# A change to a kernel

A Trainium2 kernel in raw Bass. Each change is traced through the code before it is run; then its result is given, and at the end why.

## The inputs

From the reference program:

~~~python
kernel_name = 'mk_vit_tower_d4_tok_img768_r4_b3973d'
~~~

The reference program's inputs, by name, type and shape:

~~~text
x: float32 [16, 3, 96, 96]
L0_tok_W: float32 [192, 768]
L0_tok_b: float32 [192]
L0_tok_pos: float32 [1, 36, 192]
L0_attn_W_attn: float32 [192, 576]
L0_attn_b_attn: float32 [576]
L0_attn_W_proj: float32 [192, 192]
L0_attn_b_proj: float32 [192]
L0_ffn_router_w: float32 [192, 8]
L0_ffn_router_b: float32 [8]
L0_ffn_w1: float32 [8, 192, 512]
L0_ffn_w2: float32 [8, 192, 512]
L0_ffn_w3: float32 [8, 512, 192]
L1_attn_qkv_w: float32 [576, 192]
L1_attn_proj_w: float32 [192, 192]
L1_attn_proj_b: float32 [192]
L1_ffn_qkv_w: float32 [192, 2304]
L1_ffn_qkv_b: float32 [2304]
L1_ffn_q_norm_w: float32 [64]
L1_ffn_q_norm_b: float32 [64]
L1_ffn_k_norm_w: float32 [64]
L1_ffn_k_norm_b: float32 [64]
L1_ffn_wg_w: float32 [192, 10]
L1_ffn_wg0_w: float32 [192, 2]
L1_ffn_wg1_w: float32 [192, 2]
L1_ffn_proj_w: float32 [768, 192]
L1_ffn_proj_b: float32 [192]
L2_attn_gamma: float32 [192]
L2_attn_beta: float32 [192]
L2_attn_w_qkv: float32 [192, 2304]
L2_attn_w_out: float32 [768, 192]
L2_attn_b_out: float32 [192]
L2_ffn_w_router: float32 [8, 192]
L2_ffn_expert_bias: float32 [8]
L2_ffn_Wg: float32 [8, 384, 192]
L2_ffn_Wu: float32 [8, 384, 192]
L2_ffn_Wd: float32 [8, 192, 384]
L2_ffn_sg: float32 [384, 192]
L2_ffn_su: float32 [384, 192]
L2_ffn_sd: float32 [192, 384]
L3_attn_Wq: float32 [192, 192]
L3_attn_bq: float32 [192]
L3_attn_Wk: float32 [192, 192]
L3_attn_bk: float32 [192]
L3_attn_Wv: float32 [192, 192]
L3_attn_bv: float32 [192]
L3_attn_Wo: float32 [192, 192]
L3_attn_bo: float32 [192]
L3_ffn_router_w: float32 [16, 192]
L3_ffn_w1: float32 [192, 3072]
L3_ffn_w2: float32 [3072, 192]
~~~

## The kernel

This version passes the check below. Parts that the changes do not touch are left out, as marked.

~~~python
from contextlib import ExitStack
import numpy as np
import concourse.bass as bass
from concourse import mybir
ALU = mybir.AluOpType
ACT = mybir.ActivationFunctionType
F32 = mybir.dt.float32
BF16 = mybir.dt.bfloat16
X = mybir.AxisListType.X
B, N, C = 16, 36, 192
NC_ = 2
CR = (128, C - 128)
CB = (CR[0], CR[1] + 1)
TP = 96
NG = B * N // TP
TAU = 3
HB = 8
HN = HB * N
NB = N // TAU
TOKF = 768 // 128
VW = 64
EPS = 1e-5
FEPS = float(np.finfo(np.float32).eps)
class Attn:
    def __init__(self, name, heads_of_group, dim, slot, stride, token_major, rope=False, qk_norm=False,
                 mask=None, gated=False, double_ln=False):
        self.name, self.hg, self.dim, self.slot, self.stride = name, heads_of_group, dim, slot, stride
        self.ng = 12 // heads_of_group
        self.fq = heads_of_group * dim
        self.fv = heads_of_group * slot
        self.rows = heads_of_group * stride
        self.tm, self.rope, self.qk_norm = token_major, rope, qk_norm
        self.mask, self.gated, self.double_ln = mask, gated, double_ln
        self.v0 = self.ng * 2 * self.fq
        self.width = self.v0 + self.ng * self.fv
# ... lines 36 to 42 stand in the diff
        return u % self.ng, u // self.ng
class Moe:
    def __init__(self, name, slots, chunks, up, act, experts, topk, owner, lag):
        self.name, self.slots, self.chunks, self.up, self.act = name, slots, chunks, up, act
        self.experts, self.topk, self.owner, self.lag = experts, topk, owner, lag
        self.gated = {"l0f": 7, "l2f": 11, "l3f": 17}[name]
        self.rings = 1 if name == "l0f" else 2
        self.bank = 0 if up else 2
        self.per = chunks * 2
        self.units = slots * self.per
# ... lines 53 to 73 left out
        u, before = self.at(i), self.at(i - 1) if i else 0
        return i == 0 or (self.expert(u), self.unit(u)[1]) != (self.expert(before), self.unit(before)[1])
A0 = Attn("l0a", 3, 16, 32, N, True, rope=True, mask="causal")
# ... lines 77 to 79 left out
ATTNS = [A0, A1, A2, A3]
# ... lines 81 to 84 left out
MOES = [M0, M2, M3]
A0.then, A1.then, A2.then, A3.then = M0, None, M2, M3
UNIT0 = {a.name: sum(x.units for x in ATTNS[:i]) for i, a in enumerate(ATTNS)}
TM0 = {A0.name: 0, A1.name: A0.units}
# ... lines 89 to 94 left out
RING = 2
PARTS = 9
# ... lines 97 to 100 left out
PADDED = [A0, A1, A3]
# ... lines 102 to 106 left out
CONSTS = ["ident", "posb", "bias0", "mh", "rope", "masks", "bias", "gb", "qn", "ebias", "wr0", "wr1", "wr2", "wr3", "sel"]
# ... lines 108 to 126 left out
def bass_vit_tower(nc, t, out):
    with ExitStack() as ctx:
# ... lines 129 to 132 left out
        PS = ctx.enter_context(nc.psum_tensor("PS", [128, 8, 512], F32))
        PSF = PS[:, :, :].rearrange("p b n -> p (b n)")
# ... lines 135 to 139 left out
        H = sb("H", [TP, NG, C])
        XN = sb("XN", [TP, NG, 256])
        XT = sb("XT", [128, NC_, B * N])
        ACC = sb("ACC", [128, NG, C])
# ... lines 144 to 152 left out
        cst = sb("cst", [128, 128])
        mh = sb("mh", [128, 6])
        nhalf = sb("nhalf", [128, 16])
        tri = sb("tri", [128, 16, 16])
        rope = sb("rope", [TP, 2, TAU, 96])
# ... lines 158 to 161 left out
        qn = sb("qn", [128, 4])
        qs = sb("qs", [128, 4])
# ... lines 164 to 173 left out
        RD = [sb(f"RD{r}", [128, 4 * C]) for r in range(RING)]
        ACCB = MIX[0:TP, 4 * HN:4 * HN + NG * C // 2].bitcast(BF16).rearrange("p (g f) -> p g f", g=NG)
        SG = [MIX[:, r * HN:(r + 1) * HN] for r in range(2)]
        T2 = ACC[0:TP, 0:4, :].rearrange("p g f -> p (g f)")
        sm = sb("sm", [128, 4, HB])
        ssq = sb("ssq", [TP, 3, 12])
# ... lines 180 to 191 left out
        DW = [sb("DW0", [128, 4, 2 * C], F32R)]
# ... lines 193 to 195 left out
        with ExitStack() as place:
            def sb1(name, shape, dt=F32):
                return place.enter_context(nc.sbuf_tensor(name, shape, dt))
            QB = [sb1(f"QB{r}", [128, HB, 128]) for r in range(2)]
            KS = [sb1(f"KS{r}", [128, HN]) for r in range(2)]
            VS = sb1("VS", [128, HB, 768])
            ES = [sb1(f"ES{r}", [128, HN]) for r in range(2)]
            PN = [sb1(f"PN{r}", [128, HB, VW]) for r in range(2)]
            PT = [sb1(f"PT{r}", [128, 512]) for r in range(2)]
            TX = [sb1(f"TX{r}", [TP, TAU * 256]) for r in range(2)]
# ... lines 206 to 211 left out
        def weight(m, e, j):
            if m is M2:
                flat = wqkv["l1f"][:, :, :].rearrange("p c f -> p (c f)")
            elif e < 6:
# ... lines 216 to 219 left out
        def picks(m, e):
            c = e if m.experts == 8 else 8 + e
            return selr[:, c:c + 1].to_broadcast([128, 128])
# ... lines 223 to 226 left out
        WL.append(sb("WL1", [128, NC_, WG_], F32R))
        DW.append(sb("DW1", [128, 4, 2 * C], F32R))
        AH = [sb(f"AH{r}", [128, HN], F32R) for r in range(PARTS)]
        AL = [sb(f"AL{r}", [128, HN], F32R) for r in range(PARTS)]
        S = {n: sem(n) for n in (
            "in_first", "in_const", "gu_in0", "gu_in1", "dn_in0", "dn_in1", "out_written", "h_out",
            "centred", "patch_summed", "pads",
            "ln_stats", "ln_rstd", "ln_normed", "ln_turned", "xt0_ready", "xt1_ready", "xv0_ready", "xv1_ready",
            "x_high", "x1_high", "x1_low", "x_split",
            "tm_ready", "tm_square", "tm_taken", "tm_sum", "tm_rstd", "tm_done", "qk_ready", "q_sb", "q1_sb", "k_sb", "v_ready", "v_sb",
            "s_ready", "s_taken", "e_ready", "p_sb", "pt_ready", "pt_sb", "o_ready", "o_sb", "y_ready",
            "bias_added", "y_taken", "qk_pads",
            "logits", "gates_made", "gates_in", "r_shift", "r_tanh", "r_half", "r_square", "r_exp",
            "g_ready", "sg_ready", "a_ready", "am_ready", "ah_hi", "ah_lo", "w3_done",
            "gu_hi", "gu_lo", "dn_hi", "dn_lo",
            "comb_made", "ct_ready", "ct_sb", "cb_ready", "cb_sb0", "cb_sb1", "f_sb", "ysum_ready",
            "grid_ready", "grid_sb", "grid_s", "grid_e", "grid_o", "grid_turned", "grid_osb",
            "dve_step", "pool_step",
        )}
# ... lines 246 to 252 left out
        FIRST = CONSTS.index("bias0") + 1
        consts = [(dst[tuple(slice(None) for _ in dst.shape)], t[n]) for dst, n in zip(
            [cst, posb, bias[:, 0, :], mh, rope, masks, bias[:, 1:, :], gb, qn, ebias, *wr, sel], CONSTS)]
        def xt_copy(copy, c, j, grid):
            k, cols = CR[c], slice(HN * j, HN * (j + 1))
            if grid:
                for tau in range(TAU):
                    o = XT[0:k, c, cols].rearrange("k (s b m t) -> k t b s m", s=3, b=HB, t=TAU)[:, tau]
                    i = PS[0:k, 4 + 2 * j + c, tau * TP:(tau + 1) * TP].rearrange("k (b s m) -> k b s m", b=HB, s=3)
# ... lines 262 to 268 left out
        def xv_half(c, j, rows):
            return XV[0:rows, c, :].rearrange("k (b n) -> k b n", b=B)[:, HB * j:HB * (j + 1), 0:N]
        def grid_product(j):
            qkv = GQ.rearrange("p (j k f) -> p j k f", j=2, k=3)
            prod = OT[0:TP, 0:9 * C] if j == 0 else VS[0:TP, :, :].rearrange("p i f -> p (i f)")[:, 0:9 * C]
            return (prod, qkv[:, j, :, 0:C].unsqueeze(2).to_broadcast([TP, 3, 3, C]),
                    qkv[:, j, :, C:2 * C].unsqueeze(1).to_broadcast([TP, 3, 3, C]))
        def q_views(a, u, h):
            q = QB[u % 2][0:a.fq, :, h * a.stride:h * a.stride + N]
            if a.tm:
                return (q.rearrange("f b (n t) -> f b n t", t=TAU),
                        PS[0:a.fq, 0, 0:HN].rearrange("f (t b n) -> f b n t", t=TAU, b=HB))
            return q, PS[0:a.fq, 0, 0:HN].rearrange("f (b n) -> f b n", b=HB)
        block = ctx.enter_context(nc.Block())
        def tile(ap2, j, tau, width=TP):
            return ap2[:, HN * j + tau:HN * (j + 1):TAU]
        @block.sync
        def _(sp):
# ... lines 287 to 289 left out
            def qkv(a):
                for c in range(NC_):
                    sp.dma_start(wqkv[a.name][0:CB[c], c, :], t[f"wqkv_{a.name}_{c}"]).then_inc(in_att[a.name], 16)
# ... lines 293 to 315 left out
            for c in range(NC_):
                sp.dma_start(wg[0:CB[c], c, :], t[f"wg_{c}"]).then_inc(in_att["grid"], 16)
# ... lines 318 to 327 left out
            for hh in range(2):
                for par in range(2):
                    sp.dma_start(GH[N * hh:N * (hh + 1), par], GP[VW * par:VW * par + N, hh]).then_inc(S["gates_in"], 16)
            sp.wait_ge(S["v_ready"], V0["l2a"])
            sp.wait_ge(S["tm_ready"], TM0["l1f"] + A1.units)
# ... lines 333 to 349 left out
        def _(pe):
            mm, tr = nc.tensor.matmul, nc.tensor.transpose
# ... lines 352 to 369 left out
            def router(i, e, stage, j):
                wait_xt(stage, j)
                if j == 0:
                    pe.wait_ge(S["x_split"], 2 * MOES.index(STAGES[stage][1]) + 1)
# ... lines 374 to 379 left out
            def moe(m, stage):
                u0, mi = MU0[m.name], MOES.index(m)
# ... lines 382 to 426 left out
                def down(i):
                    u = m.at(i)
                    s, j, ch = m.unit(u)
                    I = u0 + i
# ... lines 431 to 436 left out
                    W, hi, lo = DW[s % RING][:, ch], AH[I % PARTS][:, :], AL[I % PARTS][:, :]
# ... lines 438 to 443 left out
                    mm(FB(j, 1), both, lo, start=False, stop=final).then_inc(S["w3_done"], 1)
                def by_tokens(j):
                    f1, f2 = summed(m, j, 0), summed(m, j, 1)
# ... lines 447 to 475 left out
            def attention(a, stage):
                u0 = UNIT0[a.name]
                W, P2 = wqkv[a.name], wp[a.name]
                def gate_logits():
                    wait_xv(a, 1)
                    for i in range(HB):
                        for c in range(NC_):
                            last = mm(PS[:, 0, i * GRP:(i + 1) * GRP], XV[0:CB[c], c, 2 * i * VW:2 * (i + 1) * VW],
                                      wr[1][0:CB[c], c, :], start=(c == 0), stop=(c == NC_ - 1))
                    last.then_inc(S["logits"], 1)
                def token_major(u):
                    g, j = a.unit(u)
                    if u >= 1:
                        if a.qk_norm:
                            pe.wait_ge(S["tm_taken"], u)
                        else:
                            pe.wait_ge(S["tm_done"], TM0[a.name] + u)
                    if g == 0:
                        wait_xt(stage, j)
                    for tau in range(TAU):
                        for c in range(NC_):
                            last = mm(PSF[0:TP, 1024 + tau * 2 * a.fq:1024 + (tau + 1) * 2 * a.fq],
                                      tile(XT[0:CB[c], c, 0:B * N], j, tau),
                                      W[0:CB[c], c, g * 2 * a.fq:(g + 1) * 2 * a.fq],
                                      start=(c == 0), stop=(c == NC_ - 1))
                    last.then_inc(S["tm_ready"], 1)
                def qk(u):
                    g, j = a.unit(u)
                    U = u0 + u
                    if a.tm:
                        pe.wait_ge(S["tm_done"], TM0[a.name] + u + 1)
                    if a.gated and u == 0:
                        pe.wait_ge(S["r_shift"], 2)
# ... lines 509 to 523 stand in the diff
                                last = tr(PS[0:a.fq, k, tau * TP:(tau + 1) * TP],
                                          TX[u % 2][:, (2 * tau + k) * a.fq:(2 * tau + k + 1) * a.fq],
                                          cst[0:TP, 0:TP])
                        else:
                            for c in range(NC_):
                                off = (2 * g + k) * a.fq
                                last = mm(PS[0:a.fq, k, 0:HN].rearrange("f (b n) -> f b n", b=HB), W[0:CB[c], c, off:off + a.fq],
                                          xv_half(c, j, CB[c]), start=(c == 0), stop=(c == NC_ - 1))
                    last.then_inc(S["qk_ready"], 1)
                def values(j, p):
                    pair, part = 4 * j + p // a.vparts, p % a.vparts
                    wait_xv(a, j)
                    if p >= 2:
                        pe.wait_ge(S["v_sb"], V0[a.name] + j * a.vpieces + p - 1)
                    for c in range(NC_):
                        last = mm(PS[:, 4 + 2 * j + p % 2, 0:384], XV[0:CB[c], c, 2 * pair * VW:2 * (pair + 1) * VW],
                                  W[0:CB[c], c, a.v0 + 384 * part:a.v0 + 384 * (part + 1)],
                                  start=(c == 0), stop=(c == NC_ - 1))
                    last.then_inc(S["v_ready"], 1)
                def scores(u):
# ... lines 544 to 550 stand in the diff
                    if u >= 1:
                        pe.wait_ge(S["s_taken"], U)
                    for i in range(HB // 2 if a.paired else 0):
                        last = mm(PS[0:a.rows, 5, 2 * i * N:2 * (i + 1) * N], QB[u % 2][0:VW + a.fq, i, 0:a.rows],
                                  KS[u % 2][0:VW + a.fq, 2 * i * N:2 * (i + 1) * N], start=True, stop=True)
                    for b in range(0 if a.paired else HB):
                        last = mm(PS[0:a.rows, 5, b * N:(b + 1) * N], QB[u % 2][0:a.fq, b, 0:a.rows],
                                  KS[u % 2][0:a.fq, b * N:(b + 1) * N], start=True, stop=True)
                    last.then_inc(S["s_ready"], 1)
                def turn_probs(u):
                    U = u0 + u
# ... lines 562 to 564 left out
                    for i in range(HB // 2):
                        last = tr(PS[:, 4, i * 128:i * 128 + a.rows], PN[u % 2][0:a.rows, 2 * i:2 * i + 2, :],
                                  cst[0:a.rows, 0:a.rows])
                    last.then_inc(S["pt_ready"], 1)
                def mix(u):
                    U = u0 + u
                    pe.wait_ge(S["pt_sb"], U + 1)
                    if u == 0:
                        pe.wait_ge(S["v_sb"], V0[a.name] + 2 * a.vpieces)
# ... lines 574 to 576 left out
                    for b in range(HB):
                        i, r = b // 2, VW * (b % 2)
                        for h in range(a.hg):
                            last = mm(OB[a.slot * h:a.slot * (h + 1), b % 2, i * N:(i + 1) * N],
# ... lines 581 to 584 left out
                def output(tiles, groups):
                    for t6 in tiles:
                        for g in groups:
                            last = mm(Y(t6), tile(OT[0:a.fv, g * B * N:(g + 1) * B * N], t6 // TAU, t6 % TAU), P2[:, g, :],
# ... lines 589 to 592 left out
                pe.wait_ge(S["in_const"], 16 * (len(consts) - FIRST))
                if a.gated:
                    pe.wait_ge(S["centred"], 1)
                for i in range(a.units + lag + 4):
# ... lines 597 to 615 left out
                    if i == a.first_out:
                        pe.wait_ge(S["o_sb"], u0 + a.ng)
                        if a.qk_norm:
                            pe.wait_ge(S["tm_taken"], a.units)
                        elif a.tm:
                            pe.wait_ge(S["tm_done"], TM0[a.name] + a.units)
                        output(range(TAU), range(a.ng)).then_inc(S["y_ready"], 1)
                    late = i - lag - a.units
                    if late == 2:
                        pe.wait_ge(S["o_sb"], u0 + a.units - 2)
# ... lines 626 to 628 left out
                pe.wait_ge(S["s_taken"], u0 + a.units)
                turn(stage + 1, 0)
                pe.wait_ge(S["o_sb"], u0 + a.units)
# ... lines 632 to 675 left out
            pe.wait_ge(S["in_first"], 16 * FIRST)
# ... lines 677 to 685 left out
        def _(act):
            activation = nc.scalar.activation
            def evac_xt(k, kind, a, j):
# ... lines 689 to 695 left out
                if kind == "attn":
                    copy(xv_half(0, j, 128).rearrange("k b (m t) -> k t b m", t=TAU),
                         PS[:, 4 + 2 * j, 0:HN].rearrange("k (t b m) -> k t b m", t=TAU, b=HB)).then_inc(S["xv0_ready"], 1)
# ... lines 699 to 710 left out
            def up_high(m, s, part):
# ... lines 712 to 716 left out
                activation(WH[r][:, part, 0:m.width], RG[r][:, part, 0:m.width], ACT.Copy).then_inc(S["gu_hi"], 1)
            def down_high(m, s):
# ... lines 719 to 722 left out
                activation(DW[r][:, 0:m.chunks, 0:C], RD[r][:, 0:m.chunks * C].rearrange("p (k f) -> p k f", f=C),
                           ACT.Copy).then_inc(S["dn_hi"], 1)
            def moe(m, k):
                u0, mi = MU0[m.name], MOES.index(m)
                def gate(u):
# ... lines 728 to 733 left out
                    else:
                        if u >= 12 * m.rings:
                            act.wait_ge(S["ah_lo"], u0 + m.place(u - 12 * m.rings) + 1)
                        activation(af(m, u), PS[:, m.bank + u % 2, 0:HN], m.act).then_inc(S["a_ready"], 1)
                def high(i):
# ... lines 739 to 741 left out
                    else:
                        act.wait_ge(S["a_ready"], u0 + u + 1)
                    if I >= PARTS:
                        act.wait_ge(S["w3_done"], I - PARTS + 1)
                    activation(AH[I % PARTS][:, :], af(m, u), ACT.Copy).then_inc(S["ah_hi"], 1)
                def weights_turned():
                    act.wait_ge(S["ct_ready"], mi + 1)
                    e2 = 2 * m.experts
                    activation(CT[0:e2, :].rearrange("p (j n) -> p j n", j=2), PS[0:e2, 4:7:2, 0:HN],
                               ACT.Copy).then_inc(S["ct_sb"], 1)
                def spread(e):
                    act.wait_ge(S["cb_ready"], 16 * mi + 2 * e + 1)
                    activation(weight(m, e, 0), PS[:, 6, 0:HN], ACT.Copy).then_inc(cb_sb[0], 1)
# ... lines 755 to 778 left out
                for j in range(2):
                    act.wait_ge(S["w3_done"], u0 + m.half_end(j))
                    for part in range(2):
                        activation(summed(m, j, part), FB(j, part), ACT.Copy).then_inc(S["f_sb"], 1)
            def router_tanh(i, w):
                act.wait_ge(S["r_shift"], i + 1)
                activation(rl[0:TP, 1, 0:w], rl[0:TP, 0, 0:w], ACT.Tanh, scale=1.0 / 16).then_inc(S["r_tanh"], 1)
            def router_squares(i, w):
# ... lines 787 to 789 left out
                activation(x, x, ACT.Square, bias=nhalf[0:TP, 0:1]).then_inc(S["r_square"], 1)
                act.wait_ge(S["r_square"], n + 1)
                activation(x, x, ACT.Square, scale=4.0).then_inc(S["r_square"], 1)
# ... lines 793 to 797 left out
            def attention(a, stage):
                u0 = UNIT0[a.name]
                def keys(u):
                    U = u0 + u
                    act.wait_ge(S["qk_ready"], U + 1)
                    if U >= 2:
                        act.wait_ge(S["s_ready"], U - 1)
                    if a.tm:
                        o = KS[u % 2][0:a.fq, :].rearrange("f (p t) -> f t p", t=TAU)
                        i = PS[0:a.fq, 1, 0:HN].rearrange("f (t p) -> f t p", t=TAU)
                    else:
# ... lines 809 to 825 stand in the diff
                        activation(o, i, ACT.Copy).then_inc(S["k_sb"], 1)
                def queries(u):
                    U = u0 + u
                    if u == 0:
                        act.wait_ge(S["pads"], PADDED.index(a) + 1)
# ... lines 831 to 841 stand in the diff
                    o = 384 * (p % a.vparts)
                    activation(VS[:, 4 * j + p // a.vparts, o:o + 384], PS[:, 4 + 2 * j + p % 2, 0:384],
                               ACT.Copy).then_inc(S["v_sb"], 1)
                def exps(u):
                    U = u0 + u
# ... lines 847 to 849 left out
                def probs_turned(u):
                    U = u0 + u
# ... lines 852 to 855 left out
                    activation(view(PT[u % 2][:, :]), view(PS[:, 4, :]), ACT.Copy).then_inc(S["pt_sb"], 1)
                def outs(u):
                    U = u0 + u
# ... lines 859 to 861 left out
                    activation(OT[0:a.fv, o:o + HN].rearrange("f (i r n) -> f r i n", i=4, r=2),
                               OB[0:a.fv, :, :].rearrange("f r (i n) -> f r i n", i=4), ACT.Copy).then_inc(S["o_sb"], 1)
                def square(u):
                    n = u + 1
                    act.wait_ge(S["tm_ready"], TM0[a.name] + n)
                    if u >= 1:
                        act.wait_ge(S["tm_sum"], u)
                    activation(T2[:, :], PSF[0:TP, 1024:1024 + TAU * 256], ACT.Square).then_inc(S["tm_square"], 1)
                    act.wait_ge(S["qk_ready"], u0 + u - 1)
                    activation(TX[u % 2][:, :], PSF[0:TP, 1024:1024 + TAU * 256], ACT.Copy).then_inc(S["tm_taken"], 1)
                lag = 1 if a.tm else 0
                for i in range(a.units + lag + 4):
                    if a.qk_norm and i < a.units:
                        square(i)
                    if i == 0:
                        for p in range(a.vpieces):
# ... lines 878 to 880 left out
                            if a.gated and p == 7:
                                router_exp(1, HB * GRP, 128)
                    for p in pieces(a, i):
                        vals(1, p)
                    if 0 <= i - lag < a.units:
                        keys(i - lag)
                        if a.tm:
# ... lines 888 to 893 left out
                        outs(i - lag - 4)
                    if a.then and 4 <= i < 6:
                        up_high(a.then, 0, i - 4)
                    if a.then and i == 6:
                        down_high(a.then, 0)
# ... lines 899 to 908 stand in the diff
                e = sg1[:, 1, 0:108]
                activation(e, e, ACT.Exp, scale=0.25).then_inc(S["grid_e"], 1)
            def grid_attention(stage):
                for i in range(0, NG):
                    if i == 3:
                        evac_xt(stage, "grid", None, 1)
                    act.wait_ge(S["grid_ready"], i + 1)
                    activation(GQ[:, i * 576:(i + 1) * 576].rearrange("p (n w) -> p n w", n=2),
                               PS[0:TP, 2 * (i % 2):2 * (i % 2) + 2, 0:288], ACT.Copy).then_inc(S["grid_sb"], 1)
                    if i == NG - 2:
                        exponential(0)
                for j in range(2):
                    for g in range(TAU * j, TAU * (j + 1)):
                        act.wait_ge(S["grid_turned"], g + 1)
                        activation(GT[:, 3 * g * TP:3 * (g + 1) * TP], PS[0:64, 4 + g % 2, 0:3 * TP],
                                   ACT.Copy).then_inc(S["grid_osb"], 1)
                    if j == 0:
                        exponential(1)
            for n, (dst, src) in enumerate(consts):
                nc.scalar.dma_start(dst, src).then_inc(S["in_first" if n < FIRST else "in_const"], 16)
            y = 0
            for i, (kind, arg) in enumerate(STAGES):
                if kind == "moe":
                    moe(arg, i)
                    continue
                y += 1
                if arg is A3:
                    clear_pairs()
                evac_xt(i, kind, arg, 0)
                if kind == "attn":
                    act.wait_ge(S["in_const"], 16 * (len(consts) - FIRST))
                    attention(arg, i)
                    continue
                grid_attention(i)
        @block.vector
        def _(dve):
            V = nc.vector
            count = [0]
            def link(ins):
                count[0] += 1
                ins.then_inc(S["dve_step"], 1)
                dve.wait_ge(S["dve_step"], count[0])
            def statistics(n, src, j):
# ... lines 952 to 958 left out
                V.tensor_scalar(var[:, TAU * j:TAU * (j + 1)], mv[:, TAU * j:TAU * (j + 1), 1], EPS, None,
                                ALU.add).then_inc(S["ln_stats"], 1)
            def normalised(n, src, j):
                dve.wait_ge(S["ln_rstd"], n + 1)
                for g in range(TAU * j, TAU * (j + 1)):
                    last = V.tensor_scalar(XN[:, g, 0:C], src[:, g, 0:C], mv[:, g, 0:1], rstd[:, g:g + 1],
                                           ALU.subtract, ALU.mult)
                return last
            def evac_xt(k, kind, a, j):
                def copy(o, i):
                    if kind == "attn" and a.double_ln:
                        return V.tensor_scalar(o, i, gb[0:64, 1:2], gb[0:64, 3:4], ALU.mult, ALU.add)
# ... lines 971 to 973 left out
                if kind == "attn":
                    dve.wait_ge(S["xt1_ready"], 2 * k + j + 1)
                    V.tensor_copy(xv_half(1, j, CB[1]), XT[0:CB[1], 1, HN * j:HN * (j + 1)].rearrange("k (b n) -> k b n", b=HB)
                                  ).then_inc(S["xv1_ready"], 1)
            def layer_norm(k, j, parts=(0, 1, 2)):
# ... lines 979 to 986 left out
                        statistics(n, H, j)
                if double and 1 in parts:
                    link(normalised(n, H, j))
                n, src = (n + 1, XN) if double else (n, H)
                if 1 in parts:
# ... lines 992 to 1002 stand in the diff
                r = s % RING
                dve.wait_ge(S["gu_hi"], 2 * slot_index(m, s) + part + 1)
                V.tensor_tensor(WL[r][:, part, 0:m.width], RG[r][:, part, 0:m.width],
                                WH[r][:, part, 0:m.width].bitcast(F32), ALU.subtract).then_inc(S["gu_lo"], 1)
            def down_low(m, s):
                r = s % RING
                dve.wait_ge(S["dn_hi"], slot_index(m, s) + 1)
                raw, W = RD[r][:, 0:m.chunks * C].rearrange("p (k f) -> p k f", f=C), DW[r][:, 0:m.chunks, :]
                V.tensor_tensor(W[:, :, 256:384], raw[:, :, 0:128], W[:, :, 0:128].bitcast(F32), ALU.subtract)
                V.tensor_tensor(W[:, :, C:256], raw[:, :, 128:C], W[:, :, 128:C].bitcast(F32),
                                ALU.subtract).then_inc(S["dn_lo"], 1)
            def split_x(m, j):
                mi, cols = MOES.index(m), slice(HN * j, HN * (j + 1))
# ... lines 1016 to 1021 left out
            def softmax(rows, w, parts, logits, add=None):
                G = w[0]
                view = lambda k, o, n: rl[0:rows, k, 0:G * w[1]].rearrange("p (g e) -> p g e", g=G)[:, :, o:o + n]
                for n_, (o, n) in enumerate(parts):
                    link(V.tensor_reduce(rs[0:rows, n_, 0:G], logits[:, :, o:o + n], X, ALU.max))
                    last = V.tensor_tensor(view(0, o, n), logits[:, :, o:o + n],
                                           rs[0:rows, n_, 0:G].unsqueeze(2).to_broadcast([rows, G, n]), ALU.subtract)
                return last, view
            def normalise(rows, w, parts, view, r):
                dve.wait_ge(S["r_exp"], r + 1)
                G = w[0]
                for n_, (o, n) in enumerate(parts):
                    link(V.tensor_reduce(rs[0:rows, n_, 0:G], view(1, o, n), X, ALU.add))
                    link(V.reciprocal(rs[0:rows, n_, 0:G], rs[0:rows, n_, 0:G]))
                    link(V.tensor_tensor(view(2, o, n), view(1, o, n),
                                         rs[0:rows, n_, 0:G].unsqueeze(2).to_broadcast([rows, G, n]), ALU.mult))
            def top_mask(dst, sel, rows, G, E, k):
# ... lines 1039 to 1120 left out
            def moe(m, k):
                u0, mi = MU0[m.name], MOES.index(m)
                def product(u):
                    U = u0 + u
                    dve.wait_ge(S["sg_ready"], SG0[m.name] + u + 1)
                    if u >= 12 * m.rings:
                        dve.wait_ge(S["ah_lo"], u0 + m.place(u - 12 * m.rings) + 1)
                    V.tensor_tensor(af(m, u), SG[u % 2][:, :], PS[:, 2 + u % 2, 0:HN], ALU.mult).then_inc(S["a_ready"], 1)
                def weigh(i):
                    u = m.at(i)
                    dve.wait_ge(S["a_ready"], u0 + u + 1)
                    dve.wait_ge(S["cb_ready"], 16 * mi + m.run(i) + 1)
                    V.tensor_tensor(af(m, u), af(m, u), PS[:, m.run(i) % 2, 0:HN], ALU.mult).then_inc(S["am_ready"], 1)
# ... lines 1134 to 1180 left out
            def stream(k, j):
# ... lines 1182 to 1190 left out
                elif kind == "moe":
                    dve.wait_ge(S["ysum_ready"], 2 * MOES.index(a) + j + 1)
# ... lines 1193 to 1208 left out
                else:
# ... lines 1210 to 1213 left out
                    V.tensor_tensor(flat, PS[0:TP, 2 - 2 * j, 0:2 * C], flat, ALU.add)
                    last = V.tensor_tensor(H[:, g + 2, :], Y(g + 2), H[:, g + 2, :], ALU.add)
# ... lines 1216 to 1220 left out
            def gates(a):
                dve.wait_ge(S["logits"], 2)
                logits = PS[:, 0, 0:HB * GRP].rearrange("p (g e) -> p g e", g=HB)
                parts = [(0, 10), (10, 2), (12, 2)]
                last, view = softmax(128, (HB, GRP), parts, logits)
                last.then_inc(S["r_shift"], 1)
                normalise(128, (HB, GRP), parts, view, 1)
                p, m10 = view(2, 0, 10), view(3, 0, 10)
                top_mask(m10, p, 128, HB, 10, 2)
                link(V.tensor_tensor(m10, m10, p, ALU.mult))
                tot = rs[:, 0, 0:HB]
                link(V.tensor_reduce(tot, m10, X, ALU.add))
# ... lines 1233 to 1235 left out
                link(V.tensor_scalar(w0, w0, 4.0, None, ALU.mult))
                link(V.tensor_tensor(tot, tot, view(2, 10, 2)[:, :, 1], ALU.mult))
                link(V.tensor_tensor(m10, m10, tot.unsqueeze(2).to_broadcast([128, HB, 10]), ALU.mult))
                sh = view(2, 12, 2)
                link(V.tensor_tensor(sh, sh, w0[:, :, 0:1].to_broadcast([128, HB, 2]), ALU.mult))
                for hh in range(2):
                    V.tensor_copy(GP[:, hh, 0, :], sh[:, :, hh])
                    last = V.tensor_copy(GP[:, hh, 1:6, :].rearrange("p g b -> p b g"), m10[:, :, hh:10:2])
# ... lines 1244 to 1270 stand in the diff
                    V.tensor_scalar(ssq[:, 1, :], ssq[:, 0, :], 1.0 / 64, EPS, ALU.mult, ALU.add).then_inc(S["tm_sum"], 1)
# ... lines 1272 to 1285 stand in the diff
                    last.then_inc(S["q_sb"], 1)
                def shift(u):
                    U = u0 + u
                    dve.wait_ge(S["s_ready"], U + 1)
                    if U >= 2:
                        dve.wait_ge(S["p_sb"], U - 1)
                    s = PS[0:a.rows, 5, 0:HN].rearrange("p (b k) -> p b k", b=HB)
                    e = ES[u % 2][0:a.rows, :].rearrange("p (b k) -> p b k", b=HB)
                    mx = sm[0:a.rows, 0, :]
                    if a.mask:
                        mk = masks[:, 0 if a.mask == "causal" else 1, :]
                        link(V.tensor_tensor(e, s, mk.unsqueeze(1).to_broadcast([a.rows, HB, N]), ALU.add))
                        s = e
                    link(V.tensor_reduce(mx, s, X, ALU.max))
                    V.tensor_tensor(e, s, mx.unsqueeze(2).to_broadcast([a.rows, HB, N]),
                                    ALU.subtract).then_inc(S["s_taken"], 1)
                def norm(u):
                    U = u0 + u
                    dve.wait_ge(S["e_ready"], U + 1)
                    e = ES[u % 2][0:a.rows, :].rearrange("p (b k) -> p b k", b=HB)
                    tot, inv = sm[0:a.rows, 1, :], sm[0:a.rows, 2, :]
                    link(V.tensor_reduce(tot, e, X, ALU.add))
                    link(V.reciprocal(inv, tot))
                    if a.gated:
# ... lines 1310 to 1313 left out
                        link(V.tensor_tensor(pairs, pairs, GH[:, :, g, 4 * j:4 * (j + 1)], ALU.mult))
                    if u == 0 and a in PADDED:
                        dve.wait_ge(S["pads"], PADDED.index(a) + 1)
                    if U >= 2:
                        dve.wait_ge(S["pt_ready"], U - 1)
                    V.tensor_tensor(PN[u % 2][0:a.rows, :, 0:N], e, inv.unsqueeze(2).to_broadcast([a.rows, HB, N]),
                                    ALU.mult).then_inc(S["p_sb"], 1)
                lag = 1 if a.tm else 0
# ... lines 1322 to 1335 stand in the diff
                        norm(i - lag - 2)
                    if a.then and 5 <= i < 7:
                        up_low(a.then, 0, i - 5)
                    if a.then and i == 7:
                        down_low(a.then, 0)
                    if 0 <= i - a.first_out - 1 < 3:
                        layer_norm(stage + 1, 0, (i - a.first_out - 1,))
            def grid_attention():
                qkv = GQ.rearrange("p (j k f) -> p j k f", j=2, k=3)
                for j in range(2):
                    dve.wait_ge(S["grid_sb"], 3 * j + 3)
                    prod, q, k = grid_product(j)
                    link(V.tensor_tensor(prod.rearrange("p (q k f) -> p q k f", q=3, k=3), q, k, ALU.mult))
                    sc = sg1[:, 0, 0:108]
                    link(V.tensor_reduce(sc, prod.rearrange("p (s d) -> p s d", d=16), X, ALU.add))
# ... lines 1351 to 1354 left out
                    V.tensor_tensor(e3, s3, mx.unsqueeze(3).to_broadcast([TP, 3, 12, 3]),
                                    ALU.subtract).then_inc(S["grid_s"], 1)
                    dve.wait_ge(S["grid_e"], j + 1)
                    link(V.tensor_reduce(mx, e3, X, ALU.add))
                    link(V.reciprocal(mx, mx))
                    link(V.tensor_tensor(e3, e3, mx.unsqueeze(3).to_broadcast([TP, 3, 12, 3]), ALU.mult))
# ... lines 1361 to 1363 left out
                    for ki in range(3):
                        v = qkv[:, j, ki, 2 * C:3 * C].rearrange("p (n d) -> p n d", n=12)
                        w = p4[:, :, ki, :].unsqueeze(3).to_broadcast([TP, 3, 12, 16])
                        vv = v.unsqueeze(1).to_broadcast([TP, 3, 12, 16])
                        link(V.tensor_tensor(o if ki == 0 else tmp, w, vv, ALU.mult))
                        if ki:
                            last = V.tensor_tensor(o, o, tmp, ALU.add)
# ... lines 1371 to 1378 left out
            dve.wait_ge(S["in_first"], 16 * FIRST)
            for i, (kind, arg) in enumerate(STAGES):
                if i == 0 or STAGES[i - 1][0] != "attn":
                    layer_norm(i, 0)
                second_half_in(i)
# ... lines 1384 to 1395 stand in the diff
            for j in range(2):
                stream(len(STAGES), j)
        @block.gpsimd
        def _(pool):
            G = nc.gpsimd
            count = [0]
            def link(ins):
                count[0] += 1
                ins.then_inc(S["pool_step"], 1)
                pool.wait_ge(S["pool_step"], count[0])
            G.memset(nhalf[:, :], -0.5)
            link(G.memset(tri[:, :, :], 1.0))
            link(G.affine_select(out=tri[:, :, :], in_=tri[:, :, :], compare_op=ALU.is_gt, fill=0.0, base=0,
                                 pattern=[[1, 16], [-1, 16]], channel_multiplier=0))
            def pads(a):
# ... lines 1411 to 1416 stand in the diff
                if arg is A0 or arg is A1:
                    pads(arg)
                for j in range(2):
                    for second in range(2 if double else 1):
                        pool.wait_ge(S["ln_stats"], n + 1)
                        r = rstd[:, TAU * j:TAU * (j + 1)]
                        G.tensor_tensor(r, var[:, TAU * j:TAU * (j + 1)], nhalf[0:TP, 0:TAU], ALU.pow).then_inc(S["ln_rstd"], 1)
                        n += 1
                if arg is A3:
                    pads(arg)
                if arg is A0:
                    pool.wait_ge(S["in_const"], 16 * (len(consts) - FIRST))
                if kind != "moe":
                    pool.wait_ge(S["ln_normed"], 2 * i + 2)
                    G.tensor_tensor(H[:, :, :], H[:, :, :], bias[:, 1 + y, :].unsqueeze(1).to_broadcast([TP, NG, C]),
                                    ALU.add).then_inc(S["bias_added"], 1)
                    y += 1
                elif arg.up:
                    mi, u0 = MOES.index(arg), MU0[arg.name]
                    for n_ in range(arg.units):
                        u = arg.at(n_)
                        if not arg.weighted(u):
                            continue
                        j, e = arg.unit(u)[1], arg.expert(u)
                        pool.wait_ge(S["a_ready"], u0 + u + 1)
                        pool.wait_ge(cb_sb[j], 8 * mi + e + 1)
                        G.tensor_tensor(af(arg, u), af(arg, u), weight(arg, e, j), ALU.mult).then_inc(S["am_ready"], 1)
                if kind == "attn" and arg.qk_norm:
                    for u in range(arg.units):
                        pool.wait_ge(S["tm_sum"], u + 1)
                        G.tensor_tensor(ssq[:, 2, :], ssq[:, 1, :], nhalf[0:TP, 0:12], ALU.pow).then_inc(S["tm_rstd"], 1)
def layouts(a):
# ... lines 1449 to 1518 left out
    mh = z(128, 6)
# ... lines 1520 to 1530 left out
    t["rope"] = np.stack([np.tile(w[tok], (1, 1, 6)) for w in (cos, sin)], axis=1)
# ... lines 1532 to 1548 left out
~~~

## The check

Each version is built for the chip and then run in the instruction-level simulator with its race detector on. The run must end, and the outputs must be finite and agree with the reference within bounds. A version can fail by a data race, a semaphore race, a deadlock, NaN or inf, wrong values, a read of memory that it has not written, or a refusal by the build. The simulator fills memory that was never written with NaN and refuses most reads of bytes that still belong to an earlier tile.

## Change 1, to the kernel above

~~~diff
--- before.py
+++ after.py
@@ -36,7 +36,7 @@
         self.vparts = self.ng * self.fv // 384
         self.vpieces = 4 * self.vparts
         self.units = 2 * self.ng
-        self.paired = dim == 16 and not token_major
+        self.paired = dim == 16
         self.lag = 1 if token_major else 0
         self.first_out = max(self.ng + self.lag + 4, self.units + 1 if token_major else 0)
     def unit(self, u):
@@ -509,15 +509,24 @@
                     if u >= 1:
                         pe.wait_ge(S["q_sb"], U)
                         pe.wait_ge(S["k_sb"], U)
-                        if a.paired:
+                        if a.paired and not a.tm:
                             pe.wait_ge(S["q1_sb"], u)
                     for k in range(2):
-                        if a.paired:
+                        if a.paired and a.tm:
+                            for tau in range(TAU):
+                                for r in range(2):
+                                    o = (2 * tau + k) * VW
+                                    last = mm(PS[VW * r:VW * (r + 1), k, tau * TP // 2:(tau + 1) * TP // 2].rearrange("f (i m) -> f i m", m=NB),
+                                              TX[u % 2][:, o:o + VW],
+                                              cst[0:TP, 0:TP].rearrange("p (i r m) -> p r i m", r=2, m=NB)[:, r],
+                                              start=True, stop=True)
+                        elif a.paired:
+                            wide = VW if k == 0 else a.fq
                             for r in range(2):
                                 for c in range(NC_):
                                     off = (2 * g + k) * a.fq
-                                    last = mm(PS[VW * r:VW * r + a.fq, k, 0:HN // 2].rearrange("f (b n) -> f b n", n=N),
-                                              W[0:CB[c], c, off:off + a.fq], xv_half(c, j, CB[c])[:, r:HB:2, :],
+                                    last = mm(PS[VW * r:VW * r + wide, k, 0:HN // 2].rearrange("f (b n) -> f b n", n=N),
+                                              W[0:CB[c], c, off:off + wide], xv_half(c, j, CB[c])[:, r:HB:2, :],
                                               start=(c == 0), stop=(c == NC_ - 1))
                         elif a.tm:
                             for tau in range(TAU):
@@ -544,7 +553,7 @@
                     U = u0 + u
                     pe.wait_ge(S["q_sb"], U + 1)
                     pe.wait_ge(S["k_sb"], U + 1)
-                    if a.paired:
+                    if a.paired and not a.tm:
                         pe.wait_ge(S["q1_sb"], u + 1)
                     if u == 0:
                         pe.wait_ge(S["v_sb"], V0[a.name] + a.vpieces)
@@ -809,17 +818,21 @@
                         o, i = KS[u % 2][0:a.fq, :], PS[0:a.fq, 1, 0:HN]
                     if a.paired:
                         if u == 0:
-                            act.wait_ge(S["qk_pads"], 1)
+                            act.wait_ge(S["qk_pads"], PADDED.index(a) // 2 + 1)
                         for r in range(2):
                             rows = slice(VW * r, VW * r + a.fq)
+                            if a.tm:
+                                o = KS[u % 2][rows, :].rearrange("f (i r m t) -> f r t i m", r=2, m=NB, t=TAU)[:, r]
+                                last = activation(o, PS[rows, 1, 0:HN // 2].rearrange("f (t i m) -> f t i m", t=TAU, m=NB), ACT.Copy)
+                                continue
                             last = activation(KS[u % 2][rows, :].rearrange("f (i r n) -> f i r n", r=2, n=N)[:, :, r],
                                               PS[rows, 1, 0:HN // 2].rearrange("f (i n) -> f i n", n=N), ACT.Copy)
                         last.then_inc(S["k_sb"], 1)
-                        for h in range(a.hg):
-                            last = activation(QB[u % 2][rows, 0:HB // 2, h * N:(h + 1) * N],
-                                              PS[rows, 0, 0:HN // 2].rearrange("f (i n) -> f i n", n=N), ACT.Copy,
-                                              scale=mh[rows, h:h + 1])
-                        last.then_inc(S["q1_sb"], 1)
+                        if not a.tm:
+                            rows, h = VW + a.fq, a.hg - 1
+                            activation(QB[u % 2][0:rows, 0:HB // 2, h * N:(h + 1) * N],
+                                       PS[0:rows, 0, 0:HN // 2].rearrange("f (i n) -> f i n", n=N), ACT.Copy,
+                                       scale=mh[0:rows, h:h + 1]).then_inc(S["q1_sb"], 1)
                     elif a.qk_norm:
                         activation(o, i, ACT.Identity, bias=qn[:, 3:4], scale=qn[:, 2:3]).then_inc(S["k_sb"], 1)
                     else:
@@ -831,11 +844,14 @@
                     if U >= 2:
                         act.wait_ge(S["s_ready"], U - 1)
                     for h in range(a.hg):
-                        o, i = q_views(a, u, h)
                         if a.qk_norm:
+                            o, i = q_views(a, u, h)
                             last = activation(o, i, ACT.Identity, bias=qs[:, 2 * h + 1:2 * h + 2], scale=qs[:, 2 * h:2 * h + 1])
                         else:
-                            last = activation(o, i, ACT.Copy, scale=mh[0:a.fq, h:h + 1])
+                            rows = VW + a.fq
+                            o = QB[u % 2][0:rows, 0:HB // 2, h * N:(h + 1) * N].rearrange("f i (m t) -> f t i m", t=TAU)
+                            last = activation(o, PS[0:rows, 0, 0:HN // 2].rearrange("f (t i m) -> f t i m", t=TAU, m=NB), ACT.Copy,
+                                              scale=mh[0:rows, h:h + 1])
                     last.then_inc(S["q_sb"], 1)
                 def vals(j, p):
                     act.wait_ge(S["v_ready"], V0[a.name] + j * a.vpieces + p + 1)
@@ -899,10 +915,9 @@
                     if a is A0 and i == 7:
                         activation(selr[:, :], sel[:, 0:24], ACT.Copy)
             def clear_pairs():
-                zero = nhalf[:, 0:1].to_broadcast([128, 4 * 128])
+                zero = nhalf[:, 0:1].to_broadcast([128, HN])
                 for r in range(2):
-                    activation(QB[r][:, 0:HB // 2, :].rearrange("p i n -> p (i n)"), zero, ACT.Copy, scale=0.0)
-                    last = activation(KS[r][:, :], zero[:, 0:HN], ACT.Copy, scale=0.0)
+                    last = activation(KS[r][:, :], zero, ACT.Copy, scale=0.0)
                 last.then_inc(S["qk_pads"], 1)
             def exponential(j):
                 act.wait_ge(S["grid_s"], j + 1)
@@ -992,11 +1007,36 @@
                     statistics(n, src, j)
                 if 2 in parts:
                     normalised(n, src, j).then_inc(S["ln_normed"], 1)
+            def rotate(a, u):
+                u0, f2 = UNIT0[a.name], TAU * 2 * a.fq
+                src, t2 = PSF[0:TP, 1024:1024 + f2], T2[:, 0:f2]
+                if u == 0:
+                    dve.wait_ge(S["qk_pads"], 1)
+                if u >= 2:
+                    dve.wait_ge(S["qk_ready"], u0 + u - 1)
+                dve.wait_ge(S["tm_ready"], TM0[a.name] + u + 1)
+                co = rope[:, 0, :, :].rearrange("p t f -> p (t f)")
+                si = rope[:, 1, :, :].rearrange("p t f -> p (t f)")
+                V.tensor_tensor(T2[:, f2:2 * f2], src, co, ALU.mult)
+                V.tensor_tensor(t2[:, 0:f2:2], src[:, 1:f2:2], si[:, 0:f2:2], ALU.mult)
+                link(V.tensor_tensor(t2[:, 1:f2:2], src[:, 0:f2:2], si[:, 1:f2:2], ALU.mult))
+                V.tensor_tensor(TX[u % 2][:, 0:2 * TAU * VW].rearrange("p (n x) -> p n x", x=VW)[:, :, 0:a.fq],
+                                T2[:, f2:2 * f2].rearrange("p (n x) -> p n x", x=a.fq),
+                                t2.rearrange("p (n x) -> p n x", x=a.fq), ALU.add).then_inc(S["tm_done"], 1)
+            def first_rotation(a):
+                dve.wait_ge(S["in_const"], 16 * (len(consts) - FIRST))
+                for h in range(2):
+                    V.tensor_scalar(qs[:, 2 * h:2 * h + 1], qn[:, 0:1], mh[:, 3 + h:4 + h], None, ALU.mult)
+                    last = V.tensor_scalar(qs[:, 2 * h + 1:2 * h + 2], qn[:, 1:2], mh[:, 3 + h:4 + h], None, ALU.mult)
+                link(last)
+                rotate(a, 0)
             def second_half_in(k):
                 kind, a = STAGES[k]
                 if kind != "moe":
                     evac_xt(k, kind, a, 0)
                 layer_norm(k, 1)
+                if a is A0:
+                    first_rotation(a)
                 if kind != "moe":
                     evac_xt(k, kind, a, 1)
             def up_low(m, s, part):
@@ -1244,27 +1284,12 @@
                 last.then_inc(S["gates_made"], 1)
             def attention(a, stage):
                 u0 = UNIT0[a.name]
-                def token_major(u):
-                    n = TM0[a.name] + u
-                    f2 = TAU * 2 * a.fq
-                    src = PSF[0:TP, 1024:1024 + f2]
-                    tx, t2 = TX[u % 2][:, 0:f2], T2[:, 0:f2]
-                    if a.rope:
-                        if u >= 2:
-                            dve.wait_ge(S["qk_ready"], u0 + u - 1)
-                        dve.wait_ge(S["tm_ready"], n + 1)
-                        co = rope[:, 0, :, :].rearrange("p t f -> p (t f)")
-                        si = rope[:, 1, :, :].rearrange("p t f -> p (t f)")
-                        V.tensor_tensor(tx, src, co, ALU.mult)
-                        V.tensor_tensor(t2[:, 0:f2:2], src[:, 1:f2:2], si[:, 0:f2:2], ALU.mult)
-                        link(V.tensor_tensor(t2[:, 1:f2:2], src[:, 0:f2:2], si[:, 1:f2:2], ALU.mult))
-                        V.tensor_tensor(tx, tx, t2, ALU.add).then_inc(S["tm_done"], 1)
-                    else:
-                        dve.wait_ge(S["tm_rstd"], u + 1)
-                        dve.wait_ge(S["tm_taken"], u + 1)
-                        V.tensor_tensor(tx.rearrange("p (h d) -> p h d", d=64), tx.rearrange("p (h d) -> p h d", d=64),
-                                        ssq[:, 2, :].unsqueeze(2).to_broadcast([TP, 12, 64]),
-                                        ALU.mult).then_inc(S["tm_done"], 1)
+                def normalised_heads(u):
+                    dve.wait_ge(S["tm_rstd"], u + 1)
+                    dve.wait_ge(S["tm_taken"], u + 1)
+                    tx = TX[u % 2][:, 0:TAU * 2 * a.fq].rearrange("p (h d) -> p h d", d=64)
+                    V.tensor_tensor(tx, tx, ssq[:, 2, :].unsqueeze(2).to_broadcast([TP, 12, 64]),
+                                    ALU.mult).then_inc(S["tm_done"], 1)
                 def mean_square(u):
                     dve.wait_ge(S["tm_square"], u + 1)
                     link(V.tensor_reduce(ssq[:, 0, :], T2[:, :].rearrange("p (h d) -> p h d", d=64), X, ALU.add))
@@ -1272,14 +1297,13 @@
                 def queries(u):
                     U = u0 + u
                     dve.wait_ge(S["qk_ready"], U + 1)
-                    if u == 0 and a.paired:
-                        dve.wait_ge(S["qk_pads"], 1)
                     if U >= 2:
                         dve.wait_ge(S["s_ready"], U - 1)
-                    for h in range(a.hg if a.paired else 0):
-                        last = V.tensor_scalar(QB[u % 2][0:a.fq, 0:HB // 2, h * N:(h + 1) * N],
-                                               PS[0:a.fq, 0, 0:HN // 2].rearrange("f (i n) -> f i n", n=N),
-                                               mh[0:a.fq, h:h + 1], None, ALU.mult)
+                    rows = VW + a.fq
+                    for h in range(a.hg - 1 if a.paired else 0):
+                        last = V.tensor_scalar(QB[u % 2][0:rows, 0:HB // 2, h * N:(h + 1) * N],
+                                               PS[0:rows, 0, 0:HN // 2].rearrange("f (i n) -> f i n", n=N),
+                                               mh[0:rows, h:h + 1], None, ALU.mult)
                     for h in range(0 if a.paired else a.hg):
                         o, i = q_views(a, u, h)
                         last = V.tensor_scalar(o, i, mh[0:a.fq, 3 + h:4 + h], None, ALU.mult)
@@ -1322,14 +1346,14 @@
                 for i in range(a.units + lag + 4):
                     if a.qk_norm and i < a.units:
                         mean_square(i)
-                    if a.rope and i < a.units:
-                        token_major(i)
+                    if a.rope and 1 <= i < a.units:
+                        rotate(a, i)
                     if not a.tm and 0 <= i - lag < a.units:
                         queries(i - lag)
                     if 0 <= i - lag - 1 < a.units:
                         shift(i - lag - 1)
                     if a.qk_norm and i < a.units:
-                        token_major(i)
+                        normalised_heads(i)
                     if a.gated and i == 0:
                         gates(a)
                     if 0 <= i - lag - 2 < a.units:
@@ -1384,12 +1408,6 @@
                 if kind == "moe":
                     moe(arg, i)
                 elif kind == "attn":
-                    if arg is A0:
-                        dve.wait_ge(S["in_const"], 16 * (len(consts) - FIRST))
-                        for h in range(2):
-                            V.tensor_scalar(qs[:, 2 * h:2 * h + 1], qn[:, 0:1], mh[:, 3 + h:4 + h], None, ALU.mult)
-                            last = V.tensor_scalar(qs[:, 2 * h + 1:2 * h + 2], qn[:, 1:2], mh[:, 3 + h:4 + h], None, ALU.mult)
-                        link(last)
                     attention(arg, i)
                 else:
                     grid_attention()
@@ -1411,6 +1429,11 @@
                 for r in range(2):
                     last = G.memset(PN[r][:, :, N:], 0.0)
                 last.then_inc(S["pads"], 1)
+                if a is A0:
+                    for r in range(2):
+                        G.memset(TX[r][:, 0:2 * TAU * VW], 0.0)
+                        last = G.memset(KS[r][:, :], 0.0)
+                    last.then_inc(S["qk_pads"], 1)
             y = n = 0
             for i, (kind, arg) in enumerate(STAGES):
                 double, moe = kind == "attn" and arg.double_ln, kind == "moe"
~~~

### Trace

**1. The hunks in order.**
- `paired` loses `not token_major`, so A0 (dim 16) becomes paired.
- `qk`: A0 gets selection matmuls from TX into PS banks 0 and 1; A3's q product widens to 64 columns.
- `scores`: the q1_sb wait is only for non-token-major.
- ACT `keys`: qk_pads threshold, A0's KS layout, A3's q1 part is now one head over 112 rows.
- ACT `queries`: A0 writes QB[0:112, 0:4].
- `clear_pairs`: clears KS only.
- DVE: `rotate` and `first_rotation` move unit 0 into `second_half_in`; T2 widens to 576 columns.
- DVE `token_major` is split; `queries` does heads 0 and 1 over 112 rows without a qk_pads wait.
- The loop rotates units 1 to 7; the qs setup moves.
- Pool: memsets of TX and KS, plus one qk_pads increment.

**2. Shapes of A0.** hg 3 and dim 16 give fq = 48, ng = 4, units = 8, rows = 108. TX has 768 columns; `2 * TAU * VW` = 384. The source order is tau, then q(48), k(48), so block n = 2·tau + k lies at 64n, which is `o = (2 * tau + k) * VW`. Last block: tau 2, k 1, o = 320, end 384. Consistent.

**3. Selection matmuls.** Stationary is TX [96, 64]; moving is `cst[0:TP, 0:TP]` seen as (i 4, r 2, m 12), one r, so [96, 4, 12]. Output is [64, 48] at partitions 64r, columns 48·tau, ending at 144. Token p = 12b + m with b = 2i + r, because `tile` steps by TAU from HN·j + tau. Each call has `start=True` and `stop=True`, and no accumulation group is open in these banks across them, so cleared bits do no harm. K is 96 in every call, one row tile; column starts 0 and 64 are legal. Operands are fp32 in SBUF and the output is PSUM.

**4. Does anything read TX columns 48 to 63 of a block before they exist?** Pool writes `G.memset(TX[r][:, 0:2 * TAU * VW], 0.0)` for r = 0, 1, and the last KS memset carries the qk_pads increment. Rotate(0) waits `qk_pads` 1, overwrites 48 of each 64, and increments tm_done; PE waits tm_done u+1. GpSimd's queue is strict FIFO and each core takes its share in order, so completion of the last memset covers the earlier ones.

**5. KS of A0.** ACT waits qk_pads for index 0//2+1 = 1, then writes rows 64r to 64r+47 at (i, r, m, t) for that r. Output and input are both [48, 3, 4, 12]. Column 72i + 36r + 3m + t is batch 2i+r, token 3m+t. Other columns and rows 48 to 63 stay zero through all eight units, since no other printed A0 write touches them. Units u ≥ 2 wait `s_ready` U-1 before reusing the buffer.

**6. QB and the scores of A0.** ACT reads `PS[0:rows, 0, 0:HN // 2]`, rows = 112. Rows 48 to 63 of PS are written (TX's zeros). QB[0:112, 0:4, 0:108] is covered by three heads of 36. The product over 112 rows picks batch 2i+r, because KS is zero in the other half. `mh` rows 64 to 111 in columns 0 to 2 were already used by A3's old ACT code. The rows of mh at 48 to 63 are filled in unseen lines, but they meet zero keys.

**7. Semaphore counts.** A0: k_sb is incremented once after the r loop (the `continue` leaves `last` set); q_sb once in ACT `queries`. PE's `q_sb` U and `k_sb` U still match; q1_sb is skipped in both places. A3: ACT increments q1_sb once per unit, PE waits u and u+1. qk_pads: Pool makes 1, ACT's clear_pairs makes 2, and A3's index 2//2+1 = 2. ACT itself waited for 1 during A0, so its increment follows Pool's. The DVE wait for 1 is in A0, long before ACT's second increment.

**8. Can the early rotation deadlock?** DVE now waits `tm_ready` 1 before `evac_xt(k, kind, a, 1)`. PE's `token_major(0)` has j = 0 and needs `wait_xt(stage, 0)`; DVE's half of that is `evac_xt(k, kind, a, 0)`, issued earlier. If PE turns half 1 first, it needs ln_normed from `layer_norm(k, 1)`, also issued earlier. `values(0, p)` needs only xv half 0. in_const comes from DMAs that ACT issues first. Pool's new memsets precede ln_rstd but have no printed wait. PE's loop order at lines 597 to 615 is left out, so no hidden half-1 wait can be excluded, but none is printed.

**9. Rotation bytes.** T2 is 768 wide: cosine product at 288:576, sine part at 0:288. The link on the third op waits for a later op than the first two on DVE's FIFO, so the add reads finished data. Each multiply has one PSUM input. PE's next token_major waits tm_done. T2 aliases ACC; A1's square already uses all 768 columns during attention. What ACC holds at stage 0 is in lines left out.

**10. A3's QB without the clear.** Columns `off:off + wide`, last group 288 to 352, lie inside W. PS bank 0 is written on all 128 rows. DVE writes heads 0 and 1, ACT head 2, each over 112 rows, so all 108 columns of QB[0:112, 0:4] are fresh. No clear is needed, and the removed DVE wait on qk_pads went with it. The QB space shared with the expert buffers is safe: the write follows qk_ready, later on PE than its expert matmuls.

**11. Do ACT and DVE now share a PSUM bank in A3?** After `qk_ready` U+1, DVE reads `PS[0:rows, 0, 0:HN // 2]` and ACT, after its two key copies, reads the same bank over the same 112 partitions. Formerly DVE had rows 0 to 47 and ACT 64 to 111, in different quadrants. Nothing orders the two reads. The Trainium skill's PSUM page says that ScalarE and VectorE reads of one bank × quadrant at the same time raise a collision on hardware. Neither read changes bytes, and PE's next write waits for q_sb, k_sb and q1_sb. A race of values therefore does not exist; only a bank check that counts read against read would object.

**12. Remainder.** `normalised_heads` keeps both waits and the operands of the old branch. `first_rotation` waits in_const before reading qn, mh and rope. A1 has `paired` false by its 128-row `qn` use, so `PADDED.index` is reached only for A0 and A3. TX's later ACT copy for A1 covers all 768 columns.

**13. Weighing.** Data layout, padding and counts all agree. The one standing exposure is step 11, two unordered reads of bank 0, which fails only if reads alone are counted as a bank conflict; the next is the hidden PE order in step 8. The riskiest new access to memory contents is PE's read of the padded TX and KS, closed by `dve.wait_ge(S["qk_pads"], 1)` and the ACT wait of the same semaphore. The forecast is a pass, with B as the main alternative.

Verdict before the run: it passes the check (chance of passing: 60 in 100).

### Result

The version failed with a data race.

~~~text
PsumBankConflict: PSUM bank conflict (core 0): Activation READ(PS) and the earlier DVE READ(PS) both use PSUM bank 0, partitions 0-31, and nothing orders them: the earlier instruction is DVE instruction #972 and engine Activation is only synchronized with DVE instructions through #968.
Prior Instruction I-9708 : DVE TensorScalarPtr out=[dt.float32@QB0_set+36:[[1024, 112], [128, 4], [1, 36]]] in=[dt.float32@PS_set:[[4096, 112], [1, 144]], dt.float32@mh_set+1:[[6, 112], [1, 1]]] op0=AluOpType.mult reverse0=False op1=AluOpType.bypass reverse1=False apply_transpose=False is_tensor_scalar_addr=False is_scalar_tensor_tensor=False is_tensor_tensor_scan=False negate_second_output=False  update:S[q_sb]++1
Current Instruction I-7350 : ACT Activation out=[dt.float32@QB0_set+72:[[1024, 112], [128, 4], [1, 36]]] in=[dt.float32@PS_set:[[4096, 112], [1, 144]], 0, dt.float32@mh_set+2:[[6, 112], [1, 1]], 0] func=ActivationFunctionType.Copy  update:S[q1_sb]++1
~~~

## Trying a fix

Step 11 found it: DVE #972 writes QB0+36 (head 1), I-7350 writes QB0+72 (head 2), both reading bank 0. Activation knows DVE only through #968. Activation must wait for `q_sb` U + 1, which #972 raises; bank 0 has no other such pair in print.

~~~diff
--- before.py
+++ after.py
@@ -831,4 +831,5 @@
                         if not a.tm:
                             rows, h = VW + a.fq, a.hg - 1
+                            act.wait_ge(S["q_sb"], U + 1)
                             activation(QB[u % 2][0:rows, 0:HB // 2, h * N:(h + 1) * N],
                                        PS[0:rows, 0, 0:HN // 2].rearrange("f (i n) -> f i n", n=N), ACT.Copy,
~~~

DVE's last head raises `q_sb` to U + 1, the count `scores` already uses, so both DVE reads finish first. DVE's `queries` needs `qk_ready` and an older `s_ready`, nothing from this unit's `q1_sb`. A deadlock would need `exps` to lag more than DVE's `norm` allows, which is unlikely although its call is left out. The likelier loss is a second fault hidden behind this one, in the paired A0 layout or the early rotation. Chance of passing: 80 in 100.

The patched version passed the check.

The run confirms that one wait on `q_sb` orders Activation's read of bank 0 behind DVE's two, and that the printed and left-out waits reach no deadlock with it. The patch cures the fault, though the patched version was not run on a chip. It gives up the overlap between head 2 on Activation and heads 0 and 1 on DVE; heads, padding and early rotation stay as the change set them.

## Why change 1 failed

The deciding rule is in the message and on the Trainium skill's PSUM page: two engines on one bank × quadrant must be ordered, reads against reads included. Before the change, quadrants kept the two readers of A3's queries apart, and no semaphore did.

On a chip, overlapping reads raise `PSUM_COLLISION`, status 1004, and mostly return wrong data; whether these two overlap in time was not run.

The trace in hindsight. Step 11 found the exact pair, then let it go. It recalled the page's warning but wrote "A race of values therefore does not exist; only a bank check that counts read against read would object", and step 13 made that the condition. It assumed that reads which change no bytes are harmless. The PSUM page says the opposite: colliding readers mostly get wrong data. The printed code already settled it: the waits that the two reads share, `qk_ready` and from `U >= 2` also `s_ready`, are on PE's work and order neither read against the other. PE's later waits on `q_sb`, `k_sb` and `q1_sb`, cited there, order the next write, not the two reads.

Step 12's claim that `PADDED.index` is reached only for A0 and A3 holds for the `qk_pads` wait alone: `norm` and Activation's `queries` also evaluate it for A1, for `pads`. Step 8's doubt about hidden PE order concerns code that the patch does not touch, and the patched version passed.

To carry over. When a change widens a PSUM operand's partition range or splits a bank's readers between ScalarE and VectorE, recount bank × quadrant for every pair of engines, and demand an order between any two accesses from different engines that share one, even when both only read.
